# A change to a kernel

A Trainium2 kernel in Tile. Each change is traced through the code before it is run; then its result is given, and at the end why.

## The inputs

The reference program's inputs, by name, type and shape:

~~~text
x: float32 [8, 64, 128, 128]
L0_conv_w1: float32 [32, 64, 3, 3]
L0_conv_b1: float32 [32]
L0_conv_w2: float32 [9, 32, 1, 1]
L0_conv_b2: float32 [9]
L1_conv_norm1_w: float32 [64]
L1_conv_norm1_b: float32 [64]
L1_conv_norm2_w: float32 [64]
L1_conv_norm2_b: float32 [64]
L1_conv_pe_norm_w: float32 [64]
L1_conv_pe_norm_b: float32 [64]
L1_conv_m_norm_w: float32 [2, 64]
L1_conv_in_proj_w: float32 [2, 256, 64]
L1_conv_conv_w: float32 [2, 2, 128, 4]
L1_conv_conv_b: float32 [2, 2, 128]
L1_conv_xproj_w: float32 [2, 2, 36, 128]
L1_conv_dtproj_w: float32 [2, 2, 128, 4]
L1_conv_dtproj_b: float32 [2, 2, 128]
L1_conv_A_log: float32 [2, 2, 128, 16]
L1_conv_Dp: float32 [2, 2, 128]
L1_conv_outproj_w: float32 [2, 64, 128]
L1_conv_normf_w: float32 [64]
L1_conv_resconv_w: float32 [64, 64, 3, 3]
L1_conv_resconv_b: float32 [64]
L1_conv_dw1_w: float32 [64, 64, 1, 1]
L1_conv_dw1_b: float32 [64]
L1_conv_dw2_w: float32 [64, 1, 3, 3]
L1_conv_dw2_b: float32 [64]
L1_conv_ffn_in_w: float32 [340, 64, 1, 1]
L1_conv_ffn_dw_w: float32 [340, 1, 3, 3]
L1_conv_ffn_out_w: float32 [64, 170, 1, 1]
~~~

## The kernel

This version passes the check below. Parts that the changes do not touch are left out, as marked.

~~~python
from contextlib import ExitStack
import concourse.bass as bass
import concourse.tile as tile
from concourse import mybir
from concourse.masks import make_identity
from concourse._compat import with_exitstack
F32 = mybir.dt.float32
BF16 = mybir.dt.bfloat16
AF = mybir.ActivationFunctionType
ALU = mybir.AluOpType
AX = mybir.AxisListType
PSUM = bass.MemoryType.PSUM
P = 128
C = 64
HALF = 64
W = 128
ROWS = 4
N = ROWS * W
NCH = HALF // ROWS
DI = 128
DS = 16
DTR = 4
KC = 4
DEPTH = 2
HID = 170
REST_HID = HID - P
EPS = 1e-5
T = 1024
NT = 2 * NCH * N // T
PAD = KC - 1
G = 4
U = G * G
PW = W + 2
FEED, SCAN, MID, PROD, EXP, DECAY, REST = range(7)
IMAGE = 4 * NT * U
FRONT_STEP, MIX_STEP, FFN_STEP = 24, 13, 24
FRONT_AT, MIX_AT, FFN_AT = 593, 992, 1204
SILU, SOFTPLUS, GELU = 11, 18, 11
FIRST_FRONT_AT = -199
LAST_MIX_STEP, LAST_MIX_AT, LAST_FFN_STEP, LAST_FFN_AT = 16, 826, 8, 1084
PAIRS = (
    ((0, 0), (1, 0), (2, 0), (3, 0), (2, 1), (3, 1), (0, 1), (1, 1)),
    ((2, 0), (3, 0), (0, 0), (1, 0), (0, 1), (1, 1), (2, 1), (3, 1)),
)
@with_exitstack
def kernel_body(ctx: ExitStack, tc: tile.TileContext, a: dict, out: bass.AP):
    nc = tc.nc
    x = a["x"]
    B = x.shape[0]
    def logs_and_exps():
        nc.scalar.preload_act_table_set("natural_log_exp_and_others")
    def row(v):
        return v.rearrange("(c o) -> c o", o=1)
    wp = ctx.enter_context(tc.tile_pool(name="weights", bufs=1))
    def const(shape, name, dt=F32):
        return wp.tile(shape, dt, tag=name, name=name)
    dramp = ctx.enter_context(tc.tile_pool(name="spill", bufs=1, space=bass.MemoryType.DRAM))
    def dram(shape, name):
        return dramp.tile(shape, F32, tag=name, name=name + "_dram")
    def image(name):
        return dram([C, PW * PW + PW], name)
    def pixels(img):
        return img[:, 0 : PW * PW].rearrange("c (r w) -> c r w", w=PW)
    def clear(img, lo=0, hi=PW + 1):
        nc.sync.dma_start(
            img.rearrange("c (r w) -> c r w", w=PW)[:, lo:hi],
            zero.rearrange("c (o w) -> c o w", o=1).to_broadcast([C, hi - lo, PW]),
        )
    x_img, xm_img, xn_img = image("x"), image("xm"), image("xn")
    dw_img = [image(f"dw{i}") for i in range(2)]
    def copy_x(b, i):
        r = W // NCH
        nc.sync.dma_start(pixels(x_img)[:, 1 + r * i : 1 + r * i + r, 1 : W + 1], x[b, :, r * i : r * i + r, :])
    zero = const([C, PW], "zero")
# ... lines 75 to 118 left out
    wo = const([P, DEPTH, 2, 2, C], "wo")
    nc.gpsimd.memset(wo, 0.0)
    a_neg = const([P, DEPTH, 2, G, G], "a_neg")
    cbias = const([P, DEPTH, 2], "cbias")
# ... lines 123 to 133 left out
    FRONT_W, MIX_W, FFN_W = 6 * 32 + P, 12 * C, 18 * P + 2 * C + P + 2 * 9
    w_dram = [dram([P, n], f"w{i}") for i, n in enumerate((FRONT_W, MIX_W, FFN_W))]
    def front_weights(t):
        v = t[:, 0 : 6 * 32].rearrange("p (i r m) -> p i r m", i=2, m=32)
        return v[:, 0], v[:, 1], t[:, 6 * 32 : FRONT_W]
    def mix_weights(t):
        v = t[:, 0:MIX_W].rearrange("p (w i r m) -> p w i r m", w=2, i=2, m=C)
        return [(v[:, w, 0], v[:, w, 1]) for w in range(2)]
    def ffn_weights(t):
        v = t[:, 0 : 18 * P].rearrange("p (i r g m) -> p i r g m", i=2, r=3, m=P)
        o = 18 * P + 2 * C
        return v[:, 0], v[:, 1], t[:, o - 2 * C : o - C], t[:, o - C : o], t[0:C, o : o + P], t[:, o + P : FFN_W]
    with tc.tile_pool(name="wspill", bufs=1) as fp, tc.tile_pool(name="wprep", bufs=2) as pp, \
            tc.tile_pool(name="wps", bufs=4, space=PSUM) as pps:
        with tc.manual_schedule():
            wt = [fp.tile([P, n], F32, tag=f"w{i}", name=f"w{i}") for i, n in enumerate((FRONT_W, MIX_W, FFN_W))]
# ... lines 150 to 152 left out
            def twice(src, n, m, k=1):
                t = pp.tile([n, k, 2, m], F32, tag=f"twice{k * m}", name="twice")
                nc.vector.tensor_copy(t[:, :, 0, :], src.rearrange("n (m k) -> n k m", k=k))
                nc.scalar.copy(t[:, :, 1, :], src.rearrange("n (m k) -> n k m", k=k))
                return t.rearrange("n k h m -> n k (h m)")
            def turned(lhsT, rhs, m, n):
                t = pps.tile([P, N], F32, tag="wps", name="turned")
                nc.tensor.matmul(t[0:m, 0:n], lhsT, rhs, start=True, stop=True)
                return t
            def to_blocks(dst, t, k, n):
                half = dst.shape[1] // 2
                nc.vector.tensor_copy(dst[0:k, 0:n], t[0:k, 0:n])
                nc.scalar.copy(dst[k : 2 * k, half : half + n], t[k : 2 * k, 0:n])
            def by_taps(rows, taps, n, k):
                m = rows.shape[1]
                t = pp.tile([P, k, m], F32, tag=f"taps{k}", name="taps")
                nc.vector.tensor_tensor(
                    t[0:n], rows.rearrange("n (o m) -> n o m", o=1).to_broadcast([n, k, m]),
                    taps.rearrange("n (k o) -> n k o", o=1).to_broadcast([n, k, m]), ALU.mult,
                )
                return t[0:n]
            logs_and_exps()
            w1n = pp.tile([32, C * 9], F32, tag="w1n", name="w1n")
            nc.sync.dma_start(w1n, a["L0_conv_w1"].rearrange("o c i j -> o (c i j)"))
            resn = pp.tile([C, C * 9], F32, tag="resn", name="resn")
            nc.sync.dma_start(resn, a["L1_conv_resconv_w"].rearrange("o c i j -> o (c i j)"))
            dw2n = pp.tile([P, 9], F32, tag="dw2n", name="dw2n")
# ... lines 180 to 183 left out
            w2n = pp.tile([9, 32], F32, tag="w2n", name="w2n")
            nc.sync.dma_start(w2n, a["L0_conv_w2"].rearrange("o c i j -> o (c i j)"))
            dw1n = pp.tile([C, C], F32, tag="dw1n", name="dw1n")
            nc.sync.dma_start(dw1n, a["L1_conv_dw1_w"].rearrange("o c i j -> o (c i j)"))
            outn = pp.tile([C, HID], F32, tag="outn", name="outn")
# ... lines 189 to 192 left out
            for part in ((0, 0, 0, P), (1, 0, HID, P), (2, 0, HID + P, REST_HID), (2, C, P, REST_HID)):
                _, _, r0, n = part
                fn = pp.tile([P, C], F32, tag="fn", name="fn", bufs=4)
                nc.sync.dma_start(fn[0:n, :], fw[r0 : r0 + n, :])
                fdn = pp.tile([P, 9], F32, tag="fdn", name="fdn", bufs=4)
# ... lines 198 to 202 left out
            both = pp.tile([P, C], F32, tag="both", name="both", bufs=1)
# ... lines 204 to 248 left out
            sel_d = fp.tile([P, G, P], F32, tag="sel_d", name="sel_d")
            negmask = fp.tile([P, G], F32, tag="negmask", name="negmask")
# ... lines 251 to 259 left out
            for l in range(DEPTH):
                nw = pp.tile([P, 1], F32, tag="nw", name="nw")
                for h in range(2):
                    nc.sync.dma_start(nw[h * C : (h + 1) * C, :], row(a["L1_conv_m_norm_w"][l]))
                inx = pp.tile([DI, C], F32, tag="inx", name="inx")
                nc.sync.dma_start(inx, a["L1_conv_in_proj_w"][l, 0:DI, :])
                inz = pp.tile([DI, C], F32, tag="inz", name="inz")
# ... lines 267 to 270 left out
                on = pp.tile([C, DI], F32, tag="on", name="on")
# ... lines 272 to 277 left out
                for d in range(2):
                    cw = pp.tile([DI, KC], F32, tag="cw", name="cw")
# ... lines 280 to 286 left out
                    xdt = pp.tile([DTR, DI], F32, tag="xdt", name="xdt")
                    nc.sync.dma_start(xdt, a["L1_conv_xproj_w"][l, d, 0:DTR, :])
                    xbc = pp.tile([2 * DS, DI], F32, tag="xbc", name="xbc")
                    nc.sync.dma_start(xbc, a["L1_conv_xproj_w"][l, d, DTR : DTR + 2 * DS, :])
                    t = turned(xbc, ident[0:32, 0:32], DI, 32)
                    nc.scalar.copy(wbc[:, l, d, :], t[:, 0:32])
                    dtn = pp.tile([DI, DTR], F32, tag="dtn", name="dtn")
                    nc.sync.dma_start(dtn, a["L1_conv_dtproj_w"][l, d])
                    dtt = pp.tile([DTR, DI], F32, tag="dtt", name="dtt")
                    nc.scalar.copy(dtt, turned(dtn, ident, DTR, DI)[0:DTR, 0:DI])
                    nc.scalar.copy(wdt[:, l, d, :], turned(xdt, dtt, DI, DI)[:, 0:DI])
                    al = pp.tile([DI, DS], F32, tag="al", name="al")
                    nc.sync.dma_start(al, a["L1_conv_A_log"][l, d])
                    nc.scalar.activation(al, al, AF.Exp)
                    for g in range(G):
                        t = turned(sel_d[:, g, :], al, P, DS)
                        m = pp.tile([P, G, G], F32, tag="am", name="am")
# ... lines 304 to 312 left out
                    dp = pp.tile([DI, 1], F32, tag="dp", name="dp")
                    nc.sync.dma_start(dp, row(a["L1_conv_Dp"][l, d]))
                    nc.vector.tensor_scalar(dskip[:, l, d, :], ident, dp, None, ALU.mult)
    x1_dram = [dram([NCH, P, N], f"x1{i}") for i in range(2)]
    h0_dram = [dram([NT, P, N], f"h0{i}") for i in range(2)]
    h1_dram = dram([NT, P, N], "h1")
    hn0_dram = [dram([C, NT * T + 2 * PAD], f"hn0{i}") for i in range(2)]
    hn1_dram = dram([C, NT * T + 2 * PAD], "hn1")
    x2_dram = dram([NCH, P, N], "x2")
    yf_dram = dram([NT, DI, T], "yf")
    for t in (*hn0_dram, hn1_dram):
        nc.sync.dma_start(t[:, 0:PAD], zero[:, 0:PAD])
        nc.sync.dma_start(t[:, PAD + NT * T :], zero[:, 0:PAD])
    def first_row(c, h):
        return 2 * ROWS * c + ROWS * h
    steps = {}
    def at(time, phase, fn, *args):
        steps.setdefault((time, phase), []).append((fn, args))
    inp = ctx.enter_context(tc.tile_pool(name="in", bufs=2))
    wk = ctx.enter_context(tc.tile_pool(name="wk", bufs=2))
    sd = ctx.enter_context(tc.tile_pool(name="between", bufs=3, space=bass.MemoryType.DRAM))
    pw = ctx.enter_context(tc.tile_pool(name="ps_w", bufs=1, space=PSUM))
    py = ctx.enter_context(tc.tile_pool(name="ps_y", bufs=1, space=PSUM))
    pm = ctx.enter_context(tc.tile_pool(name="ps_mm", bufs=1, space=PSUM))
    pb = ctx.enter_context(tc.tile_pool(name="ps_bg", bufs=1, space=PSUM))
    pa = ctx.enter_context(tc.tile_pool(name="ps_acc", bufs=1, space=PSUM))
    turn = [0]
    def w_tile(name):
        turn[0] ^= 1
        return pw.tile([P, T], F32, tag=f"w{turn[0]}", name=name)
    def mm_tile(name):
        return pm.tile([P, N], F32, tag="mm", name=name)
    def bg_tile(name):
        return pb.tile([P, N], F32, tag="bg", name=name)
    def acc_tile(name):
        return pa.tile([P, N], F32, tag="acc", name=name)
    def stage(name):
        return wk.tile([P, T], F32, tag="stage", name=name, bufs=2)
    def tmp(name):
        return wk.tile([P, N], F32, tag="tmp", name=name, bufs=12)
    def window(img, name):
        return inp.tile([P, ROWS + 2, PW], F32, tag="win", name=name, bufs=4)
    def load_shifted(dst, img, c, h):
        for i in range(2):
            lo = PW * first_row(c, h) + i
            nc.sync.dma_start(
                dst[C * i : C * i + C].rearrange("p r w -> p (r w)"), img[:, lo : lo + (ROWS + 2) * PW]
            )
    def two_halves(outs, pair, last, wins, part, start=True, stop=True):
        for h, o in enumerate(outs):
            nc.tensor.matmul(
                o, pair[:, part, :], wins[h][:, part : part + ROWS, 0:W], start=start and part == 0, stop=False
            )
        for h, o in enumerate(outs):
            rows, lo = slice(C * h, C * h + C), 2 - h
            nc.tensor.matmul(
                o, last[rows, part, :], wins[h][rows, part : part + ROWS, lo : W + lo],
                start=False, stop=stop and part == 2,
            )
    def load_window(dst, img, c):
        for h in range(2):
            lo = PW * first_row(c, h)
            nc.sync.dma_start(
                dst[C * h : C * h + C].rearrange("p r w -> p (r w)"), img[:, lo : lo + (ROWS + 2) * PW]
            )
    def tap(win, k):
        i, j = divmod(k, 3)
        return win[:, i : i + ROWS, j : j + W]
    def as_rows(ap):
        return ap.rearrange("p (r w) -> p r w", w=W)
    class Norm:
        def means(self, ps, sq):
            self.mp = ps("ms")
            for w in range(ROWS):
                nc.tensor.matmul(
                    self.mp[:, 2 * w : 2 * w + 2], sq[:, W * w : W * w + W], half_mean, start=True, stop=True
                )
        def means_out(self):
            self.r = wk.tile([P, 2 * ROWS], F32, tag="r", name="r", bufs=4)
            nc.scalar.activation(self.r, self.mp[:, 0 : 2 * ROWS], AF.Ln, bias=eps)
            nc.scalar.activation(self.r, self.r, AF.Exp, scale=-0.5)
        def spread(self, ps):
            self.rb = ps("rb")
            for w in range(ROWS):
                for h in range(2):
                    nc.tensor.matmul(
                        self.rb[C * h : C * h + C, W * w : W * w + W],
                        self.r[:, 2 * w + h : 2 * w + h + 1].to_broadcast([P, C]), ident, start=True, stop=True,
                    )
    class Bg:
        weights = None
    def load_weights(i):
        Bg.weights = inp.tile([P, FFN_W], F32, tag="bgw", name="bgw", bufs=1)
        nc.sync.dma_start(Bg.weights[:, 0 : w_dram[i].shape[1]], w_dram[i])
    class Front:
        def __init__(self, b, c):
            self.b, self.c, self.p = b, c, b % 2
            self.n1, self.n2, self.n3 = Norm(), Norm(), Norm()
            self.t, self.wbk, self.alone = {}, {}, False
        def load_xa(self):
            self.xa = [window(x_img, "xa") for h in range(2)]
            for h in range(2):
                load_shifted(self.xa[h], x_img, self.c, h)
        def load_xb(self):
            self.xb = window(x_img, "xb")
            load_window(self.xb, x_img, self.c)
        def hidden(self, i):
            pair, last, _ = front_weights(Bg.weights)
            if i == 0:
                self.hp = acc_tile("hp")
            two_halves([self.hp[32 * h : 32 * h + 32, :] for h in range(2)], pair, last, self.xa, i)
        def hidden_out(self):
            self.ha = tmp("ha")
            nc.scalar.activation(hv[0:64, :], self.hp[0:64, :], AF.Identity, bias=b1)
            nc.scalar.activation(self.ha[0:64, :], self.hp[0:64, :], AF.Abs, bias=b1)
        def logits(self):
            self.lp = bg_tile("lp")
            for r in range(ROWS):
                o = self.lp[:, 18 * r : 18 * r + 18]
                nc.tensor.matmul(o, hv[:, W * r : W * r + W], w2v, start=True, stop=False)
                nc.tensor.matmul(o, self.ha[0:64, W * r : W * r + W], w2a, start=False, stop=True)
        def less_max(self):
            shape = [P, 2 * ROWS, 9]
            lp = self.lp[:, 0 : 18 * ROWS].rearrange("p (g k) -> p g k", k=9)
            mx = wk.tile([P, 2 * ROWS, 1], F32, tag="mx", name="mx", bufs=1)
            nc.vector.tensor_reduce(mx, lp, AX.X, ALU.max)
            self.lg = wk.tile(shape, F32, tag="lg", name="lg", bufs=1)
            nc.vector.tensor_tensor(self.lg, lp, mx.to_broadcast(shape), ALU.subtract)
        def exps(self):
            nc.scalar.activation(self.lg, self.lg, AF.Exp)
        def sums(self):
            self.sm = wk.tile([P, 2 * ROWS, 1], F32, tag="sm", name="sm", bufs=1)
            nc.vector.tensor_reduce(self.sm, self.lg, AX.X, ALU.add)
            nc.vector.reciprocal(self.sm, self.sm)
        def softmax(self):
            nc.gpsimd.tensor_tensor(self.lg, self.lg, self.sm.to_broadcast([P, 2 * ROWS, 9]), ALU.mult)
            self.sp = wk.tile([P, ROWS, 3, 18], BF16, tag="sp", name="sp", bufs=1)
        def piece(self, i):
            nc.scalar.copy(self.sp[:, :, i, :], self.lg.rearrange("p (r h) k -> p r (h k)", h=2))
        def less_piece(self, i):
            lg = self.lg.rearrange("p (r h) k -> p r (h k)", h=2)
            nc.gpsimd.tensor_tensor(lg, lg, self.sp[:, :, i, :], ALU.subtract)
        def turn(self):
            self.tp = pb.tile([54, ROWS, W], BF16, tag="bg", name="tp")
            for r in range(ROWS):
                nc.tensor.transpose(self.tp[:, r, :], self.sp[:, r, :, :].rearrange("p a k -> p (a k)"), identb)
        def turned(self):
            self.wt = wts[self.c % 2]
            nc.scalar.copy(self.wt[0:54, :], self.tp.rearrange("p r w -> p (r w)"))
        def weight(self, k):
            if not self.alone:
                self.wb = bg_tile("wb")
            else:
                if k % 2 == 0:
                    self.wbs = w_tile("wb")
                self.wb = self.wbs[:, N * (k % 2) : N * (k % 2) + N]
            self.wbk[k] = self.wb
            nc.tensor.matmul(self.wb, sel_k[:, k].rearrange("k h c -> k (h c)"), self.wt, start=True, stop=True)
        def weighted(self, k):
            self.t[k] = tmp("t")
            nc.vector.tensor_tensor(as_rows(self.t[k]), tap(self.xb, k), as_rows(self.wbk.pop(k)), ALU.mult)
        def gather(self, k):
            if self.alone and k == 0:
                self.x1 = self.t.pop(k)
            elif self.alone:
                nc.vector.tensor_tensor(self.x1, self.x1, self.t.pop(k), ALU.add)
            if self.alone:
                return
            if k == 0:
                self.acc = acc_tile("acc")
            nc.tensor.matmul(self.acc, ident, self.t.pop(k), start=(k == 0), stop=(k == 8))
        def filtered(self):
            if not self.alone:
                self.x1 = tmp("x1")
                nc.scalar.copy(self.x1, self.acc)
        def store_x1(self):
            nc.sync.dma_start(x1_dram[self.p][self.c], self.x1)
        def centered(self, ps, src):
            self.cp = ps("cp")
            nc.tensor.matmul(self.cp, center, getattr(self, src), start=True, stop=True)
        def centered_out(self):
            self.hc, self.sq = tmp("hc"), tmp("sq")
            nc.scalar.activation(self.sq, self.cp, AF.Square)
            nc.scalar.copy(self.hc, self.cp)
        def scaled(self, norm):
            nc.vector.tensor_tensor(self.hc, self.hc, norm.rb, ALU.mult)
        def first_norm(self):
            self.xn = self.hc
            nc.scalar.activation(self.xn, self.xn, AF.Identity, bias=vec["norm1_b"], scale=vec["norm1_w"])
        def pointwise(self):
            _, _, dw1 = front_weights(Bg.weights)
            self.dp = acc_tile("dwp")
            nc.tensor.matmul(self.dp, dw1, self.xn, start=True, stop=True)
        def pointwise_out(self):
            self.dwt = tmp("dwt")
            nc.scalar.activation(self.dwt, self.dp, AF.Identity, bias=vec["dw1_b"])
        def store_rows(self, img, t):
            for h in range(2):
                r0 = 1 + first_row(self.c, h)
                nc.sync.dma_start(
                    pixels(img)[:, r0 : r0 + ROWS, 1 : W + 1], as_rows(getattr(self, t)[C * h : C * h + C, :])
                )
        def second_norm(self):
            self.h0, self.sq = self.hc, tmp("sq")
            nc.scalar.activation(self.h0, self.h0, AF.Identity, bias=vec["pe_norm_b"], scale=vec["pe_norm_w"])
            nc.scalar.activation(self.sq, self.h0, AF.Square)
        def store_h(self):
            nc.sync.dma_start(h0_dram[self.p][self.c], self.h0)
        def third_norm(self):
            self.hn = tmp("hn")
            nc.vector.tensor_tensor(self.hn, self.h0, self.n3.rb, ALU.mult)
        def store_hn(self):
            for h in range(2):
                lo = PAD + N * (2 * self.c + h)
                nc.sync.dma_start(hn0_dram[self.p][:, lo : lo + N], self.hn[C * h : C * h + C, :])
        def plan(self, a):
            n1, n2, n3 = self.n1, self.n2, self.n3
            b = a - FRONT_STEP
            self.alone = a + FRONT_STEP < -2
            at(b - 5, REST, self.load_xa)
            for i in range(3):
                at(b + 1 + i, REST, self.hidden, i)
            at(b + 6, DECAY, self.hidden_out)
            at(b + 21, REST, self.logits)
            at(b + 23, DECAY, self.less_max)
            at(b + 23, DECAY, self.exps)
            at(b + 25, MID, self.sums)
            at(b + 25, REST, self.softmax)
            for i in range(3):
                at(b + 26 + 2 * i, DECAY, self.piece, i)
                if i < 2:
                    at(b + 27 + 2 * i, REST, self.less_piece, i)
            at(b + 31, REST, self.turn)
            at(b + 32, DECAY, self.turned)
            at(a + 6, REST, self.load_xb)
            for k in range(9):
                t = a + k + (k >= 3)
                at(t + 11, REST, self.weight, k)
                at(t + 12, MID, self.weighted, k)
                at(t + 13, REST, self.gather, k)
            at(a + 23, DECAY, self.filtered)
            at(a + 23, REST, self.store_x1)
            at(a + 23, REST, self.centered, acc_tile, "x1")
            at(a + 24, DECAY, self.centered_out)
            at(a + 25, REST, lambda: n1.means(bg_tile, self.sq))
            at(a + 26, DECAY, n1.means_out)
            at(a + 27, REST, n1.spread, bg_tile)
            at(a + 29, MID, self.scaled, n1)
            at(a + 29, DECAY, self.first_norm)
            at(a + 30, REST, self.pointwise)
            at(a + 31, DECAY, self.pointwise_out)
            at(a + 31, REST, self.store_rows, dw_img[self.p], "dwt")
            at(a + 31, REST, self.centered, acc_tile, "xn")
            at(a + 32, DECAY, self.centered_out)
            at(a + 33, REST, lambda: n2.means(acc_tile, self.sq))
            at(a + 34, DECAY, n2.means_out)
            at(a + 35, REST, n2.spread, acc_tile)
            at(a + 37, MID, self.scaled, n2)
            at(a + 37, DECAY, self.second_norm)
            at(a + 37, REST, self.store_h)
            at(a + 38, REST, lambda: n3.means(bg_tile, self.sq))
            at(a + 39, DECAY, n3.means_out)
            at(a + 47, REST, n3.spread, bg_tile)
            at(a + 49, MID, self.third_norm)
            at(a + 49, REST, self.store_hn)
    def plan_front(b, a):
        for i in range(NCH if b else 0):
            at(a - FRONT_STEP - 24 + i, REST, copy_x, b, i)
        at(a - FRONT_STEP - 3, REST, load_weights, 0)
        for c in range(NCH):
            Front(b, c).plan(a + FRONT_STEP * c)
    class Mix(Front):
        def load_conv(self, img, name, h):
            if h == 0:
                setattr(self, name, [])
            getattr(self, name).append(window(img, name))
            load_shifted(getattr(self, name)[h], img, self.c, h)
        def conv(self, which, win, i):
            pair, last = mix_weights(Bg.weights)[which]
            if i == 0:
                self.cv = acc_tile("cv")
            outs = [self.cv[C * h : C * h + C, :] for h in range(2)]
            two_halves(outs, pair, last, getattr(self, win), i, stop=(which == 0))
        def branch_out(self):
            self.dwv = tmp("dwv")
            nc.scalar.activation(self.dwv, self.cv, AF.Identity, bias=vec["dw2_b"])
        def load_h(self):
            self.h0 = tmp("h0")
            nc.sync.dma_start(self.h0, h0_dram[self.p][self.c])
        def add_h(self):
            nc.tensor.matmul(self.cv, ident, self.h0, start=False, stop=True)
        def load_x1(self):
            self.x1 = tmp("x1")
            nc.sync.dma_start(self.x1, x1_dram[self.p][self.c])
        def times(self):
            nc.vector.scalar_tensor_tensor(self.dwv, self.cv, vec["resconv_b"], self.dwv, ALU.add, ALU.mult)
        def plus(self):
            nc.gpsimd.tensor_tensor(self.x1, self.x1, self.dwv, ALU.add)
        def store_x2(self):
            nc.sync.dma_start(x2_dram[self.c], self.x1)
        def norm(self):
            nc.scalar.activation(self.hc, self.hc, AF.Identity, bias=vec["norm2_b"], scale=vec["norm2_w"])
        def plan(self, a):
            n1 = self.n1
            for h in range(2):
                at(a - 6 + h, REST, self.load_conv, dw_img[self.p], "dww", h)
                at(a - 4 + h, REST, self.load_conv, xm_img, "xmw", h)
            at(a - 1, REST, self.load_h)
            for i in range(3):
                at(a + i, REST, self.conv, 0, "dww", i)
                at(a + 3 + i, REST, self.conv, 1, "xmw", i)
            at(a + 3, DECAY, self.branch_out)
            at(a + 2, REST, self.load_x1)
            at(a + 5, REST, self.add_h)
            at(a + 8, MID, self.times)
            at(a + 8, REST, self.plus)
            at(a + 10, REST, self.store_x2)
            at(a + 10, REST, self.centered, bg_tile, "x1")
            at(a + 11, DECAY, self.centered_out)
            at(a + 12, REST, lambda: n1.means(bg_tile, self.sq))
            at(a + 13, DECAY, n1.means_out)
            at(a + 16, REST, n1.spread, bg_tile)
            at(a + 18, MID, self.scaled, n1)
            at(a + 18, DECAY, self.norm)
            at(a + 18, REST, self.store_rows, xn_img, "hc")
    def plan_mix(b, a, step):
        at(a - 4, REST, load_weights, 1)
        for c in range(NCH):
            Mix(b, c).plan(a + step * c)
    class Ffn:
        def __init__(self, b, c):
            self.b, self.c, self.alone = b, c, b == B - 1
            self.win, self.ga = {}, {}
        def load(self, h):
            if not self.alone:
                self.win[h] = window(xn_img, "fw")
            else:
                if h == 0:
                    self.fw = wk.tile([P, 2, T], F32, tag="bu", name="fw", bufs=4)
                self.win[h] = self.fw[:, h, 0 : (ROWS + 2) * PW].rearrange("p (r w) -> p r w", w=PW)
            load_shifted(self.win[h], xn_img, self.c, h)
        def conv(self, g, part):
            wpair, wlast, _, _, _, _ = ffn_weights(Bg.weights)
# ... lines 656 to 658 left out
            elif part == 0:
                self.p = [acc_tile("fp"), bg_tile("fp")]
            if g == 2:
                self.rest = self.p
# ... lines 663 to 670 left out
            for i in ((0,), (1,), (2,), ())[part]:
                for o, h, m in outs:
                    nc.tensor.matmul(
                        o, wpair[:, i, g, m], self.win[h][:, i : i + ROWS, 0:W], start=(i == 0), stop=False
                    )
            for i in ((), (), (0,), (1, 2))[part]:
                for o, h, m in outs:
                    rows, lo = slice(C * h, C * h + C), 2 - h
                    nc.tensor.matmul(
                        o, wlast[rows, i, g, m], self.win[h][rows, i : i + ROWS, lo : W + lo],
                        start=False, stop=(i == 2),
                    )
        def before_taps(self):
            _, _, _, _, win_b, _ = ffn_weights(Bg.weights)
            self.banks = [acc_tile("f1"), bg_tile("f1"), mm_tile("f1"), py.tile([P, N], F32, tag="y", name="f1")]
            for i, bank in enumerate(self.banks):
                lo = C * (i < 2)
                for h in range(2):
                    r0 = 3 * (i % 2)
                    nc.tensor.matmul(
                        bank[C * h : C * h + C, 0 : 3 * PW], win_b[:, lo : lo + C],
                        self.win[h][0:C, r0 : r0 + 3, :], start=True, stop=True,
                    )
        def before_taps_out(self):
            self.pre = wk.tile([P, 2, T], F32, tag="hs", name="f1", bufs=3)
            for i, bank in enumerate(self.banks):
                lo = 3 * PW * (i % 2)
                nc.scalar.copy(self.pre[:, i // 2, lo : lo + 3 * PW], bank[:, 0 : 3 * PW])
        def taps(self, i):
            _, _, _, _, _, wtap_b = ffn_weights(Bg.weights)
            win = self.pre[:, i, 0 : (ROWS + 2) * PW].rearrange("p (r w) -> p r w", w=PW)
            o = tmp("gt" if i == 0 else "ct")
            for k in range(9):
                w = wtap_b[:, 9 * (1 - i) + k : 9 * (1 - i) + k + 1]
                if k == 0:
                    nc.vector.tensor_scalar(as_rows(o), tap(win, k), w, None, ALU.mult)
                else:
                    nc.vector.scalar_tensor_tensor(as_rows(o), tap(win, k), w, as_rows(o), ALU.mult, ALU.add)
            if i == 0:
                self.gt = o
            else:
                self.rest = [None, o]
        def first_out(self, h):
            self.ga[h] = tmp("ga")
            nc.scalar.copy(self.ga[h], self.p[h])
        def gelus(self):
            if self.alone:
                nc.scalar.activation(self.gt, self.gt, AF.Gelu)
            else:
                self.gt = tmp("gt")
                nc.scalar.activation(self.gt, self.rest[0], AF.Gelu)
            for h in range(2):
                nc.scalar.activation(self.ga[h], self.ga[h], AF.Gelu)
            if not self.alone:
                logs_and_exps()
        def rest_times(self):
            nc.vector.tensor_tensor(self.gt, self.gt, self.rest[1], ALU.mult)
        def times(self, h):
            nc.vector.tensor_tensor(self.ga[h], self.ga[h], self.p[h], ALU.mult)
        def load_x2(self):
            self.o = tmp("o")
            nc.sync.dma_start(self.o, x2_dram[self.c])
        def project(self):
            _, _, wout_a, wout_b, _, _ = ffn_weights(Bg.weights)
            self.op = bg_tile("fo")
            o = [self.op[C * h : C * h + C, :] for h in range(2)]
            for h in range(2):
                nc.tensor.matmul(o[h], wout_a, self.ga[h], start=True, stop=False)
            for h in range(2):
                rows = slice(C * h, C * h + REST_HID)
                nc.tensor.matmul(o[h], wout_b[rows, :], self.gt[rows, :], start=False, stop=self.alone)
            if not self.alone:
                nc.tensor.matmul(self.op, ident, self.o, start=False, stop=True)
        def add(self):
            if self.alone:
                nc.vector.tensor_tensor(self.o, self.o, self.op, ALU.add)
            else:
                nc.scalar.copy(self.o, self.op)
        def store(self):
            for h in range(2):
                r0 = first_row(self.c, h)
                nc.sync.dma_start(
                    out[self.b, :, r0 : r0 + ROWS, :].rearrange("c r w -> c (r w)"), self.o[C * h : C * h + C, :]
                )
        def plan(self, a):
# ... lines 756 to 765 left out
            else:
                groups = ((0, 0, self.first_out, 5), (6, 2, None, 0), (14, 1, self.times, 20))
                gelus, out = GELU, 20
            for t, g, end, to in groups:
                for i in range(4):
                    at(a + t + (0 if self.alone else i), REST, self.conv, g, i)
                for h in range(2 if end else 0):
                    at(a + to, MID if end == self.times else DECAY, end, h)
            at(a + gelus, REST, self.gelus)
            at(a + gelus + 2, MID, self.rest_times)
            at(a + out - 5, REST, self.load_x2)
            at(a + out, REST, self.project)
            at(a + out + 2, DECAY, self.add)
            at(a + out + 2, REST, self.store)
    def plan_ffn(b, a, step):
        at(a - (10 if step == LAST_FFN_STEP else 4), REST, load_weights, 2)
        for c in range(NCH):
            Ffn(b, c).plan(a + step * c)
    gelu_times = {IMAGE * b + FFN_AT + FFN_STEP * c + GELU for b in range(B - 1) for c in range(NCH)}
    up, down = list(range(NT)), list(reversed(range(NT)))
    order = []
    for b in range(B):
        for l, d, ts, second in ((0, 0, up, False), (0, 1, down, True), (1, 1, down, False), (1, 0, up, True)):
            order += [(b, l, d, t, second) for t in ts]
    halves = [slice(0, N), slice(N, T)]
    class Chunk:
# ... lines 792 to 804 left out
        def load_hn(self):
            lo = T * self.t + (PAD if self.d else 0)
            hn = hn1_dram if self.l else hn0_dram[self.b % 2]
            self.hn2 = inp.tile([P, T + 2], F32, tag="hn2", name="hn2", bufs=1)
            for i in range(2):
                nc.sync.dma_start(
                    self.hn2[C * i : C * i + C, :], hn[:, lo + i : lo + i + T + 2]
                )
        def conv(self, h):
            if h == 0:
                self.xc = inp.tile([P, T], F32, tag="xc", name="xc", bufs=3)
            s = halves[h]
            self.xp = getattr(self, "xp", []) + [mm_tile("xp")]
            for i in range(2):
                nc.tensor.matmul(
                    self.xp[h], wx[:, self.l, self.d, i, :], self.hn2[:, s.start + 2 * i : s.stop + 2 * i],
                    start=(i == 0), stop=(i == 1),
                )
        def conv_out(self, h):
            nc.scalar.activation(
                self.xc[:, halves[h]], self.xp[h], AF.Identity, bias=cbias[:, self.l, self.d : self.d + 1]
            )
        def gate(self, h):
            rows, off = (slice(0, C), 0) if self.d else (slice(C, P), PAD - 1)
            self.zp = getattr(self, "zp", []) + [mm_tile("zp")]
            for i, s in enumerate(halves):
                nc.tensor.matmul(
                    self.zp[h][C * i : C * i + C, :], wz[rows, self.l, C * h : C * h + C],
                    self.hn2[rows, s.start + off : s.stop + off], start=True, stop=True,
                )
        def gate_out(self, h):
            if h == 0:
                self.gt = stage("gate")
            nc.scalar.copy(self.gt[:, halves[h]], self.zp[h])
        def silu(self):
            nc.scalar.activation(self.xc, self.xc, AF.Silu)
            if self.second:
                nc.scalar.activation(self.gt, self.gt, AF.Silu)
            logs_and_exps()
        def store_gate(self):
            self.gt_d = sd.tile([DI, T], F32, tag="gate", name="gate_dram", bufs=4)
            nc.sync.dma_start(self.gt_d, self.gt)
            self.gt = {}
        def load_gate(self, h):
            self.gt[h] = tmp("gate")
            nc.sync.dma_start(self.gt[h], self.gt_d[:, halves[h]])
        def step(self, h):
            self.dp = getattr(self, "dp", []) + [mm_tile("dp")]
            nc.tensor.matmul(
                self.dp[h], wdt[:, self.l, self.d, :], self.xc[:, halves[h]], start=True, stop=True
            )
        def step_out(self, h):
            if h == 0:
                self.dt = stage("dt")
            nc.scalar.activation(
                self.dt[:, halves[h]], self.dp[h], AF.Identity, bias=dtb[:, self.l, self.d : self.d + 1]
            )
        def softplus(self):
            dt = self.dt
            nc.scalar.activation(dt, dt, AF.Softplus)
            logs_and_exps()
        def bc(self):
            self.bcp = mm_tile("bcp")
            for i, s in enumerate(halves):
                nc.tensor.matmul(
                    self.bcp[32 * i : 32 * i + 32, :], wbc[:, self.l, self.d, :], self.xc[:, s],
                    start=True, stop=True,
                )
        def bc_out(self):
            self.bcs = tmp("bc")
            nc.scalar.copy(self.bcs[0:64, :], self.bcp[0:64, :])
        def store_bc(self):
            self.bc_d = sd.tile([2 * DS, T + 64], F32, tag="bc", name="bc_dram")
            for i, s in enumerate(halves):
                nc.sync.dma_start(self.bc_d[:, s], self.bcs[32 * i : 32 * i + 32, :])
        def store_dt(self):
            self.dt_d = sd.tile([DI, T], F32, tag="dt", name="dt_dram")
            nc.sync.dma_start(self.dt_d, self.dt)
        def dtx(self):
            self.du = stage("du")
            nc.gpsimd.tensor_tensor(self.du, self.dt, self.xc, ALU.mult)
        def store_du(self):
            self.du_d = sd.tile([DI, T], F32, tag="du", name="du_dram")
            nc.sync.dma_start(self.du_d, self.du)
        def load_channels(self, what, gp):
            src = {"dup": "du_d", "dtp": "dt_d"}[what]
            dst = inp.tile([P, 2, T], F32, tag=what, name=what, bufs=2)
            for n in range(G):
                nc.sync.dma_start(
                    dst.rearrange("(d n) g t -> n d g t", n=G)[n],
                    getattr(self, src)[64 * gp : 64 * gp + 64, :].rearrange("(g d) t -> d g t", g=2),
                )
            getattr(self, what)[gp] = dst
        def load_states(self, what, jp):
            lo = 2 * G * jp + (DS if what == "cp" else 0)
            dst = inp.tile([P, 2, T], F32, tag=f"{what}{jp}", name=what, bufs=1)
            for n in range(G):
                nc.sync.dma_start(
                    dst.rearrange("(d n) g t -> n d g t", n=G)[n],
                    self.bc_d[lo : lo + 2 * G, 0:T]
                    .rearrange("(o j n) t -> n o j t", o=1, j=2)[n].to_broadcast([32, 2, T]),
                )
            getattr(self, what)[jp] = dst
        def on_pool(self, u):
            if u % 2 or u % 8 == 4 or self.t0 + u - 1 in gelu_times:
                return False
            return True
        def over_pair(self, what, k):
            j = self.pairs[k][0]
            src = getattr(self, what)[j // 2][:, j % 2, :]
            return src.rearrange("p (o t) -> p o t", o=1).to_broadcast([P, 2, T])
        def drive(self, k):
            bu = wk.tile([P, 2, T], F32, tag="bu", name="bu", bufs=4)
            nc.gpsimd.tensor_tensor(bu, self.dup[self.pairs[k][1]], self.over_pair("bp", k), ALU.mult)
            self.bus[k] = bu
        def decay(self, u):
            k, i = divmod(u, 2)
            j, gp = self.pairs[k]
            g = 2 * gp + i
            w = w_tile("w")
            nc.scalar.activation(
                w, self.dtp[gp][:, i, :], AF.Exp, scale=a_neg[:, self.l, self.d, g, j : j + 1]
            )
            self.ws[u] = w
        def scan(self, u):
            k, i = divmod(u, 2)
            if u == 0:
                if self.first:
                    self.state = wk.tile([P, U], F32, tag="state", name="state")
                    nc.vector.memset(self.state, 0.0)
                else:
                    self.state = self.prev.state
            if i == 0:
                self.hss[k] = wk.tile([P, 2, T], F32, tag="hs", name="hs", bufs=3)
            w, hs, bu, s0 = self.ws.pop(u), self.hss[k][:, i, :], self.bus[k][:, i, :], self.column(u)
            to = hs if self.on_pool(u) else w
            if self.d == 0:
                nc.vector.tensor_tensor_scan(to, w, bu, s0, ALU.mult, ALU.add)
            else:
                nc.vector.tensor_tensor_scan(to[:, ::-1], w[:, ::-1], bu[:, ::-1], s0, ALU.mult, ALU.add)
            if self.on_pool(u):
                self.keep(u, to)
            else:
                self.ws[u] = w
        def column(self, u):
            (j, gp), i = self.pairs[u // 2], u % 2
            at = G * j + 2 * gp + i
            return self.state[:, at : at + 1]
        def keep(self, u, h):
            nc.scalar.copy(self.column(u), h[:, T - 1 : T] if self.d == 0 else h[:, 0:1])
        def product(self, u):
            k, i = divmod(u, 2)
            j, hs = self.pairs[k][0], self.hss[k][:, i, :]
            c = self.cp[j // 2][:, j % 2, :]
            if self.on_pool(u):
                nc.gpsimd.tensor_tensor(hs, hs, c, ALU.mult)
            else:
                w = self.ws.pop(u)
                nc.vector.tensor_tensor(hs, w, c, ALU.mult)
                self.keep(u, w)
        def collect(self, k):
            hs, gp = self.hss.pop(k), self.pairs[k][1]
            if k % 4 == 0:
                self.y = py.tile([P, N], F32, tag="y", name="y")
                for h, s in enumerate(halves):
                    nc.tensor.matmul(
                        self.y[C * h : C * h + C, :], dskip[:, self.l, self.d, C * gp : C * gp + C], self.xc[:, s],
                        start=True, stop=False,
                    )
            for h, s in enumerate(halves):
                for i in range(2):
                    lo = C * h + 32 * i
                    nc.tensor.matmul(
                        self.y[lo : lo + 32, :], sel_y, hs[:, i, s], start=False, stop=(k % 4 == 3)
                    )
        def load_yf(self, h):
            self.yf = tmp("yf")
            nc.sync.dma_start(self.yf, yf_dram[self.t][:, halves[h]])
        def add_yf(self):
            nc.tensor.matmul(self.y, ident, self.yf, start=False, stop=False)
        def y_out(self, h):
            self.yv[h] = tmp("yv")
            if self.second:
                nc.vector.tensor_tensor(self.yv[h], self.y, self.gt[h], ALU.mult)
            else:
                nc.scalar.copy(self.yv[h], self.y)
        def store_y(self, h):
            nc.sync.dma_start(yf_dram[self.t][:, halves[h]], self.yv[h])
        def load_h(self):
            self.h = wk.tile([P, N], F32, tag="h", name="h", bufs=2)
            nc.sync.dma_start(self.h, h1_dram[self.t] if self.l else h0_dram[self.b % 2][self.t])
        def project(self):
            self.op = mm_tile("op")
            for h in range(2):
                nc.tensor.matmul(
                    self.op, wo[:, self.l, h].rearrange("p i c -> p (i c)"), self.yv[h], start=(h == 0), stop=False
                )
            nc.tensor.matmul(self.op, ident, self.h, start=False, stop=True)
        def residual(self):
            nc.scalar.copy(self.h, self.op)
        def store_h(self):
            nc.sync.dma_start(h1_dram[self.t], self.h)
        def square(self):
            self.sq = tmp("sq")
            nc.scalar.activation(self.sq, self.op, AF.Square)
        def normed(self):
            self.hn = tmp("hn")
            nc.vector.tensor_tensor(self.hn, self.h, self.norm.rb, ALU.mult)
        def weighted(self):
            nc.scalar.activation(self.hn, self.hn, AF.Copy, scale=vec["normf_w"])
        def store_hn(self):
            for i in range(2):
                src = self.hn[C * i : C * i + C, :]
                if self.l == 0:
                    lo = PAD + T * self.t + N * i
                    nc.sync.dma_start(hn1_dram[:, lo : lo + N], src)
                else:
                    r0 = 1 + 2 * ROWS * self.t + ROWS * i
                    nc.sync.dma_start(pixels(xm_img)[:, r0 : r0 + ROWS, 1 : W + 1], as_rows(src))
        def plan(self):
            b = self.t0 - 2 * U
            def feed(t, fn, *args):
                if self.beside_front:
                    at(t, FEED, fn, *args)
                else:
                    at(t - 1, REST, fn, *args)
# ... lines 1031 to 1062 left out
            for u in range(U):
                at(b + u - 2, EXP, self.decay, u)
                at(b + u, SCAN, self.scan, u)
                at(b + u + self.on_pool(u), FEED if self.on_pool(u) else PROD, self.product, u)
            for h in range(2):
                if self.second:
# ... lines 1069 to 1071 left out
                if self.second:
                    at(b + 8 * h + 11, MID, self.y_out, h)
                else:
                    at(b + 8 * h + 11, DECAY, self.y_out, h)
                    at(b + 8 * h + 12, REST, self.store_y, h)
            if not self.second:
                return
            b += U
            n = self.norm
            at(b + 2, REST, self.load_h)
            feed(b + 5, self.project)
# ... lines 1083 to 1087 left out
            at(b + 13, DECAY, n.means_out)
            feed(b + 17, n.spread, mm_tile)
            at(b + 19, MID, self.normed)
            if self.l:
                at(b + 20, DECAY, self.weighted)
            at(b + 20, REST, self.store_hn)
    chunks = [Chunk(i) for i in range(len(order))]
    for i, c in enumerate(chunks):
        c.prev = chunks[i - 1] if i else None
        c.plan()
    rows = -(-(PW + 1) // NCH)
    for t, step, img in ((FIRST_FRONT_AT - 20, 2, dw_img[0]), (64, 8, xm_img), (192, 8, xn_img), (320, 8, dw_img[1])):
        for i in range(NCH):
            lo, hi = rows * i, min(rows * i + rows, PW + 1)
            if lo < hi:
                at(t + step * i, REST, clear, img, lo, hi)
    for b in range(B):
        a, last = IMAGE * b, b == B - 1
        plan_front(b, a - IMAGE + FRONT_AT if b else FIRST_FRONT_AT)
        plan_mix(b, a + (LAST_MIX_AT if last else MIX_AT), LAST_MIX_STEP if last else MIX_STEP)
        plan_ffn(b, a + (LAST_FFN_AT if last else FFN_AT), LAST_FFN_STEP if last else FFN_STEP)
    with tc.manual_schedule():
        for key in sorted(steps):
            for fn, args in steps[key]:
                fn(*args)
_INS = [
    "x", "L0_conv_w1", "L0_conv_b1", "L0_conv_w2", "L0_conv_b2", "L1_conv_norm1_w", "L1_conv_norm1_b",
    "L1_conv_norm2_w", "L1_conv_norm2_b", "L1_conv_pe_norm_w", "L1_conv_pe_norm_b", "L1_conv_m_norm_w",
    "L1_conv_in_proj_w", "L1_conv_conv_w", "L1_conv_conv_b", "L1_conv_xproj_w", "L1_conv_dtproj_w",
    "L1_conv_dtproj_b", "L1_conv_A_log", "L1_conv_Dp", "L1_conv_outproj_w", "L1_conv_normf_w",
    "L1_conv_resconv_w", "L1_conv_resconv_b", "L1_conv_dw1_w", "L1_conv_dw1_b", "L1_conv_dw2_w",
    "L1_conv_dw2_b", "L1_conv_ffn_in_w", "L1_conv_ffn_dw_w", "L1_conv_ffn_out_w",
]
def kernel(**inputs):
    import numpy as _np
    import concourse.bacc as _bacc
    import concourse.tile as _tile
    from concourse.bass_utils import run_bass_kernel_spmd as _run
    nc = _bacc.Bacc("TRN2", target_bir_lowering=False, num_devices=1, dynamic_dma_scratch_size=2048)
    arrays, args = {}, {}
    for name in _INS:
        v = _np.ascontiguousarray(inputs[name])
        arrays[f"in_{name}"] = v
        args[name] = nc.dram_tensor(f"in_{name}", v.shape, mybir.dt.from_np(v.dtype), kind="ExternalInput").ap()
    out = nc.dram_tensor("out_0", arrays["in_x"].shape, F32, kind="ExternalOutput").ap()
    with _tile.TileContext(nc) as tc:
        kernel_body(tc, args, out)
    r = _run(nc, [arrays], core_ids=[0])
    return r.results[0]["out_0"]
~~~

## The check

Each version is built for the chip and then run in the instruction-level simulator with its race detector on. The run must end, and the outputs must be finite and agree with the reference within bounds. A version can fail by a data race, a semaphore race, a deadlock, NaN or inf, wrong values, a read of memory that it has not written, or a refusal by the build. The simulator fills memory that was never written with NaN and refuses most reads of bytes that still belong to an earlier tile. Tile gives a tile its slot at its first write; tiles of one tag take their slots in the order in which the code first writes them, while other ready work may be reordered; a deadlock over slots is found when the kernel is built.

## Change 1, to the kernel above

~~~diff
--- before.py
+++ after.py
@@ -34,7 +34,7 @@
 FEED, SCAN, MID, PROD, EXP, DECAY, REST = range(7)
 IMAGE = 4 * NT * U
 FRONT_STEP, MIX_STEP, FFN_STEP = 24, 13, 24
-FRONT_AT, MIX_AT, FFN_AT = 593, 992, 1204
+FRONT_AT, MIX_AT, FFN_AT = 593, 990, 1202
 SILU, SOFTPLUS, GELU = 11, 18, 11
 FIRST_FRONT_AT = -199
 LAST_MIX_STEP, LAST_MIX_AT, LAST_FFN_STEP, LAST_FFN_AT = 16, 826, 8, 1084
@@ -349,7 +349,7 @@
     def stage(name):
         return wk.tile([P, T], F32, tag="stage", name=name, bufs=2)
     def tmp(name):
-        return wk.tile([P, N], F32, tag="tmp", name=name, bufs=12)
+        return wk.tile([P, N], F32, tag="tmp", name=name, bufs=11)
     def window(img, name):
         return inp.tile([P, ROWS + 2, PW], F32, tag="win", name=name, bufs=4)
     def load_shifted(dst, img, c, h):
@@ -532,7 +532,7 @@
             at(b - 5, REST, self.load_xa)
             for i in range(3):
                 at(b + 1 + i, REST, self.hidden, i)
-            at(b + 6, DECAY, self.hidden_out)
+            at(b + 5, DECAY, self.hidden_out)
             at(b + 21, REST, self.logits)
             at(b + 23, DECAY, self.less_max)
             at(b + 23, DECAY, self.exps)
@@ -547,7 +547,7 @@
             at(a + 6, REST, self.load_xb)
             for k in range(9):
                 t = a + k + (k >= 3)
-                at(t + 11, REST, self.weight, k)
+                at(t + 11, DECAY, self.weight, k)
                 at(t + 12, MID, self.weighted, k)
                 at(t + 13, REST, self.gather, k)
             at(a + 23, DECAY, self.filtered)
@@ -572,9 +572,10 @@
             at(a + 37, REST, self.store_h)
             at(a + 38, REST, lambda: n3.means(bg_tile, self.sq))
             at(a + 39, DECAY, n3.means_out)
-            at(a + 47, REST, n3.spread, bg_tile)
-            at(a + 49, MID, self.third_norm)
-            at(a + 49, REST, self.store_hn)
+            end = a + (49 if self.c < NCH - 1 else 43)
+            at(end - 2, REST, n3.spread, bg_tile)
+            at(end, MID, self.third_norm)
+            at(end, REST, self.store_hn)
     def plan_front(b, a):
         for i in range(NCH if b else 0):
             at(a - FRONT_STEP - 24 + i, REST, copy_x, b, i)
@@ -631,10 +632,10 @@
             at(a + 11, DECAY, self.centered_out)
             at(a + 12, REST, lambda: n1.means(bg_tile, self.sq))
             at(a + 13, DECAY, n1.means_out)
-            at(a + 16, REST, n1.spread, bg_tile)
-            at(a + 18, MID, self.scaled, n1)
-            at(a + 18, DECAY, self.norm)
-            at(a + 18, REST, self.store_rows, xn_img, "hc")
+            at(a + 14, REST, n1.spread, bg_tile)
+            at(a + 16, MID, self.scaled, n1)
+            at(a + 16, DECAY, self.norm)
+            at(a + 16, REST, self.store_rows, xn_img, "hc")
     def plan_mix(b, a, step):
         at(a - 4, REST, load_weights, 1)
         for c in range(NCH):
@@ -692,7 +693,7 @@
                         self.win[h][0:C, r0 : r0 + 3, :], start=True, stop=True,
                     )
         def before_taps_out(self):
-            self.pre = wk.tile([P, 2, T], F32, tag="hs", name="f1", bufs=3)
+            self.pre = wk.tile([P, 2, T], F32, tag="hs", name="f1", bufs=4)
             for i, bank in enumerate(self.banks):
                 lo = 3 * PW * (i % 2)
                 nc.scalar.copy(self.pre[:, i // 2, lo : lo + 3 * PW], bank[:, 0 : 3 * PW])
@@ -935,33 +936,32 @@
                 else:
                     self.state = self.prev.state
             if i == 0:
-                self.hss[k] = wk.tile([P, 2, T], F32, tag="hs", name="hs", bufs=3)
+                self.hss[k] = wk.tile([P, 2, T], F32, tag="hs", name="hs", bufs=4)
             w, hs, bu, s0 = self.ws.pop(u), self.hss[k][:, i, :], self.bus[k][:, i, :], self.column(u)
             to = hs if self.on_pool(u) else w
             if self.d == 0:
                 nc.vector.tensor_tensor_scan(to, w, bu, s0, ALU.mult, ALU.add)
             else:
                 nc.vector.tensor_tensor_scan(to[:, ::-1], w[:, ::-1], bu[:, ::-1], s0, ALU.mult, ALU.add)
-            if self.on_pool(u):
-                self.keep(u, to)
-            else:
+            if not self.on_pool(u):
                 self.ws[u] = w
         def column(self, u):
             (j, gp), i = self.pairs[u // 2], u % 2
             at = G * j + 2 * gp + i
             return self.state[:, at : at + 1]
-        def keep(self, u, h):
-            nc.scalar.copy(self.column(u), h[:, T - 1 : T] if self.d == 0 else h[:, 0:1])
+        def last(self, h):
+            return h[:, T - 1 : T] if self.d == 0 else h[:, 0:1]
         def product(self, u):
             k, i = divmod(u, 2)
             j, hs = self.pairs[k][0], self.hss[k][:, i, :]
             c = self.cp[j // 2][:, j % 2, :]
             if self.on_pool(u):
+                nc.gpsimd.tensor_copy(self.column(u), self.last(hs))
                 nc.gpsimd.tensor_tensor(hs, hs, c, ALU.mult)
             else:
                 w = self.ws.pop(u)
                 nc.vector.tensor_tensor(hs, w, c, ALU.mult)
-                self.keep(u, w)
+                nc.scalar.copy(self.column(u), self.last(w))
         def collect(self, k):
             hs, gp = self.hss.pop(k), self.pairs[k][1]
             if k % 4 == 0:
@@ -1123,7 +1123,7 @@
     import concourse.bacc as _bacc
     import concourse.tile as _tile
     from concourse.bass_utils import run_bass_kernel_spmd as _run
-    nc = _bacc.Bacc("TRN2", target_bir_lowering=False, num_devices=1, dynamic_dma_scratch_size=2048)
+    nc = _bacc.Bacc("TRN2", target_bir_lowering=False, num_devices=1, dynamic_dma_scratch_size=1024)
     arrays, args = {}, {}
     for name in _INS:
         v = _np.ascontiguousarray(inputs[name])
~~~

### Trace

1. The diff in order:
- `MIX_AT, FFN_AT` go to 990 and 1202. This also moves `gelu_times`, so `on_pool`.
- Tag `tmp` goes from 12 to 11 slots.
- `hidden_out` moves from b+6 to b+5 (bank `acc`, tile `ha`).
- `weight` moves from phase REST to DECAY at t+11 (bank `bg`, or `w0/w1` when alone).
- The last front chunk's `n3.spread`, `third_norm` and `store_hn` run 6 steps earlier.
- Mix's `n1.spread`, `scaled`, `norm` and `store_rows` run 2 steps earlier.
- Tag `hs` goes from 3 to 4 slots at both sites.
- `keep` is removed. For pool units the state column is copied by GpSimd in `product`; for the others ScalarE still copies it.
- `dynamic_dma_scratch_size` goes from 2048 to 1024.

2. Times: NT = 2\*16\*512/1024 = 16 and IMAGE = 1024. Mix of a non-last image starts at 990+13c, the last at 1185. Does it load xm rows before they are stored? Exact chunk offsets lie in left-out `__init__`. The last image uses 826+16c with load at 822+16c, so rows of chunk c+1 must be stored by about then. At 986+13c the non-last loads are later than that for every c (c=0: 986 against 822; c=14: 1168 against 1046). The closest, c=15, is 1181 against 1062. Not a fault.

3. Shared weights `bgw` (one slot). Mix loads at 986; the last front chunk has a = 593+360 = 953 and its last weight use is `pointwise` at 983. FFN loads at 1198; the last mix convolution is at 1185+5 = 1190. The next front loads at 1024+593-27 = 1590; the last FFN projection is 1202+360+20 = 1582. Each Python reference is replaced after its last use.

4. Banks `acc` and `bg` at the front/mix seam. Front c=15 has `n2.spread` on `acc` at 988, read by `scaled` at 990 MID. Mix `conv` first writes `acc` at 990 REST, a later phase. Front `n3.spread` on `bg` is at 994 and read at 996 MID; mix `centered` takes `bg` at 1000. `n3.means_out` runs at 992, before 994, so `self.r` is ready.

5. Mix norm: `means` a+12, `means_out` a+13 DECAY, `spread` a+14 REST, `scaled` a+16 MID, `norm` a+16 DECAY, store a+16 REST. `self.r` is written before the spread, and `hc` before its store. The next mix chunk takes `bg` at a+23. The last mix reads `bg` at 1201; FFN starts at 1202. The old times had FFN's `bg` write at 1204 against a read at 1205. That is only PE stalling on a DVE read, not a cycle, so it agrees with a passing version. The new order is cleaner.

6. Do FFN loads see all xn rows? Mix c+1 stores at 1019+13c. FFN c runs near 1202+24c: c=0 needs 1019, and c=14 needs 1201 against about 1538. In the last image stores come earlier than before while FFN stays. Closed.

7. `weight` in DECAY. For k=1, `weighted(0)` reads `bg` at a+12 MID and `weight(1)` writes at a+12 DECAY: order MID then DECAY. For k=3, `weight` is at a+15 DECAY. The previous chunk's `n3.means` wrote `bg` at a'+38 = a+14 REST, and its `means_out` reads at a+15 DECAY. Same key: does the read come first? `steps` keeps insertion order, and `Front(b, c-1).plan` ran before chunk c's, so `means_out` precedes `weight(3)`. For k=8: weight a+20, read a+21 MID, `logits` a+21 REST. `wt` is written by `turned` at a+8 DECAY, before a+11. Ordered throughout.

8. `weight` when alone: a < -26, so the last such chunk has a = -31 and weights at -20 to -11, before the decays at about -2. Pairs alternate w0/w1. The half for k odd is read at t+12 before the same tag is rewritten two pairs on.

9. `hidden_out` at b+5 DECAY follows `hidden(2)` at b+3 REST. `ha` lives one step longer, to b+21. `hv` is written at b+5; the previous chunk's `logits` read it at (b-24)+21 = b-3. Nothing overlaps.

10. State column. For u=0, `scan` reads column u at b SCAN; `product` at b+1 FEED copies `self.last(hs)` to the column, then multiplies `hs` in place. Could the multiply spoil the copied value? The copy precedes it on GpSimd. The Trainium skill's GPSIMD page says consecutive Pool instructions do not order different cores, but core k serves only its own 16 partitions, and both instructions touch the same partition in each lane. Tile also tracks the overlap. The copied tensor is `hs` in SBUF, since `to = hs` for pool units, so no Pool access to PSUM occurs. Non-pool units read `w` in PSUM with ScalarE, as is legal.

11. Is the column read before it is stored? Between the two `PAIRS` orders the shortest distance is two pairs earlier, for example (2,0) from k=2 to k=0: 16-4 = 12 steps. The copy is one step after its scan. For u=14, the copy is at b+15 FEED, before the next chunk at b+16. The first chunk memsets a fresh `state` tile, two slots. Every column is copied exactly once, because both branches of `product` copy it.

12. `on_pool` depends on t0+u-1 in `gelu_times`. 1202+11 = 1213, so u lands on 14 and 6 (for t0 a multiple of 16) instead of 0 and 8. `scan`, `product` and the plan all call the same function, so they agree. For u=14 off the pool, `product` is at b+14 PROD, and `decay` u+2 reuses the bank at b+14 EXP, after it. The name `last` could be shadowed by an attribute set in left-out `__init__`; no printed line shows one.

13. Space. Per partition, `wk`: stage 8192, tmp 22528, bu 32768, hs 32768, h 4096, small about 1040: 101392. `in`: win 12480, bgw 10312, hn2 4104, xc 12288, dup and dtp 32768, bp and cp 32768: 104720. Together 206112. Constants are partly left out; visible and inferred ones come to about 20400, giving near 226500 plus scratch 1024 against 229376. The net growth is 8192-2048-1024 = 5120. It appears to fit, but the total cannot be formed exactly. All printed DMAs are on `nc.sync`, so the smaller Pool scratch is not strained.

14. `tmp` with 11 slots. Mix holds at most h0, x1, dwv, hc, sq, about 5. Front holds ha, one or two t, x1, h0, hc or sq, about 6. A second-pass chunk holds bc, two gates, yf, yv, sq or hn, about 6. These peaks fall at different steps; reaching the limit stalls a writer and deadlocks only if the release depends on that writer. The earlier mix and last-front norms shorten lifetimes. The last FFN, step 8 with ga twice, gt, ct and o, is the densest user, and its plan is left out; no cycle can be shown there. `hs` gains a slot, which only loosens.

15. Weighing: no printed line gives a wrong order, an illegal operand or an unwritten read. The riskiest new access is the Pool copy of the state column before the in-place product, closed by order within `product` and the 12-step distance. Remaining risk lies in the 11 `tmp` slots and the space total. The forecast is a pass.

Verdict before the run: it passes the check (chance of passing: 77 in 100).

### Result

The version passed the check. It also gave the right result on a Trainium2 chip.

## Why change 1 passed

A near version deadlocked:

~~~text
DeadlockException: Deadlock detected!
Tile rb_26581 (needed by I-26582, InstMatmult from kernel.py::398) is waiting for a slot of tag 'bg' of pool 'ps_bg' (bufs=1); all of that tag's slots are held by fp_26562.
If the tiles on a line above must be live at the same time, raise bufs= for their tag or give some of them another tag.
  line 1132, in kernel: with _tile.TileContext(nc) as tc:
~~~

From that version to this one:

~~~diff
--- before.py
+++ after.py
@@ -35,5 +35,5 @@
 IMAGE = 4 * NT * U
 FRONT_STEP, MIX_STEP, FFN_STEP = 24, 13, 24
-FRONT_AT, MIX_AT, FFN_AT = 593, 992, 1202
+FRONT_AT, MIX_AT, FFN_AT = 593, 990, 1202
 SILU, SOFTPLUS, GELU = 11, 18, 11
 FIRST_FRONT_AT = -199
@@ -573,7 +573,8 @@
             at(a + 38, REST, lambda: n3.means(bg_tile, self.sq))
             at(a + 39, DECAY, n3.means_out)
-            at(a + 47, REST, n3.spread, bg_tile)
-            at(a + 49, MID, self.third_norm)
-            at(a + 49, REST, self.store_hn)
+            end = a + (49 if self.c < NCH - 1 else 43)
+            at(end - 2, REST, n3.spread, bg_tile)
+            at(end, MID, self.third_norm)
+            at(end, REST, self.store_hn)
     def plan_front(b, a):
         for i in range(NCH if b else 0):
@@ -632,8 +633,8 @@
             at(a + 12, REST, lambda: n1.means(bg_tile, self.sq))
             at(a + 13, DECAY, n1.means_out)
-            at(a + 16, REST, n1.spread, bg_tile)
-            at(a + 18, MID, self.scaled, n1)
-            at(a + 18, DECAY, self.norm)
-            at(a + 18, REST, self.store_rows, xn_img, "hc")
+            at(a + 14, REST, n1.spread, bg_tile)
+            at(a + 16, MID, self.scaled, n1)
+            at(a + 16, DECAY, self.norm)
+            at(a + 16, REST, self.store_rows, xn_img, "hc")
     def plan_mix(b, a, step):
         at(a - 4, REST, load_weights, 1)
~~~

The deciding place is bank `bg` where the non-last mix hands over to the FFN. The code decides it: `ps_bg` has `bufs=1`, and `manual_schedule` issues work in key order.

In the near version the last mix chunk has a = 992 + 13\*15 = 1187, so `n1.spread` asks for `bg` at 1203 REST. FFN chunk 0 has already taken it with `self.p = [acc_tile("fp"), bg_tile("fp")]` at 1202 REST. It frees it only after `conv` parts at 1203 to 1205 and `first_out` at 1207 DECAY. Those matmuls stand behind the spread on TensorE, and the spread waits for the slot. The message names this pair: `rb_26581` waits and `fp_26562` holds.

Here a = 1185 and `at(a + 14, REST, n1.spread, bg_tile)` gives 1199. `scaled` reads `rb` at 1201 MID, before `fp` at 1202. For this pair either change alone would put the spread at 1201, ahead of `fp` (not run alone).

The kernel before the change had `FFN_AT` 1204: the spread at 1203 came first, and `fp` merely waited for `scaled` at 1205. That kernel was protected by the order of first writes, though the read came later.

The trace in hindsight. The forecast was right. Step 5 decided it: it placed the last mix read of `bg` at 1201 against FFN's start at 1202, and it separated a stall (1204 against 1205) from a cycle. It did not spell out what a spread issued after `fp` would do.

Steps 2, 6, 11 and 12 rest partly on chunk offsets, FFN load times or the choice of `PAIRS` in left-out lines. In step 13 "about 20400" for constants is a guess, and step 14 leaves the last FFN's plan open. Its sentence that the `tmp` peaks fall at different steps is also not shown: mix chunks come every 13 steps and scan chunks every 16, so their peaks can meet. The build settles that the space fits and that 11 `tmp` slots cause no slot deadlock. The chip result was right with the Pool state copy in place.

To carry over. When start times of two phases that share a one-slot PSUM tag are shifted by different amounts, compute the last request of the earlier phase and the first request of the later one. The earlier phase's tile must be first written before a tile whose remaining matmuls are queued behind it.
